# A change to a kernel

A Trainium2 kernel in Tile. Each change is traced through the code before it is run; then its result is given, and at the end why.

## The inputs

From the reference program:

~~~python
kernel_name = 'mk_conv_seq_d2_conv_nhwc256_c2f12c'
~~~

The reference program's inputs, by name, type and shape:

~~~text
x: float32 [4, 64, 64, 256]
L0_conv_Wf: float32 [256, 32]
L0_conv_bf: float32 [32]
L0_conv_Wg: float32 [256, 32]
L0_conv_bg: float32 [32]
L0_conv_Wh: float32 [256, 128]
L0_conv_bh: float32 [128]
L0_conv_Wo: float32 [128, 256]
L0_conv_bo: float32 [256]
L1_conv_Wq: float32 [256, 256]
L1_conv_Wk: float32 [256, 256]
L1_conv_Wv1: float32 [256, 256]
L1_conv_Wv2: float32 [256, 256]
L1_conv_Wo: float32 [256, 256]
L1_conv_ln_agg_g: float32 [256]
L1_conv_ln_agg_b: float32 [256]
L1_conv_W1: float32 [256, 512]
L1_conv_b1: float32 [512]
L1_conv_W2: float32 [512, 256]
L1_conv_b2: float32 [256]
L1_conv_ln_out_g: float32 [256]
L1_conv_ln_out_b: float32 [256]
~~~

## The kernel

This version passes the check below. Parts that the changes do not touch are left out, as marked.

~~~python
import math
from contextlib import ExitStack
import concourse.bass as bass
import concourse.tile as tile
from concourse import mybir
from concourse.bass import ts
from concourse.masks import make_identity
from concourse._compat import with_exitstack
F32 = mybir.dt.float32
BF16 = mybir.dt.bfloat16
AF = mybir.ActivationFunctionType
ALU = mybir.AluOpType
AX = mybir.AxisListType
P = 128
C = 256
CQK = 32
T = 4096
N = 64
D = 32
NPAIR = 4
IG = 8
NIG = N // IG
QB = 512
NQB = T // QB
NP = T // 256
NKC = T // P
LN_EPS = 1e-5
@with_exitstack
def attention_then_triangle_kernel(
    ctx: ExitStack,
    tc: tile.TileContext,
    x, Wf, bf, Wg, bg, Wh, bh, Wo0, bo,
    Wq, Wk, Wv1, Wv2, Wo1, lag, lab, W1, b1, W2, b2, log_, lob,
    out,
):
    nc = tc.nc
    NB = x.shape[0]
    xf = x.rearrange("b h w c -> b (h w) c")
    outf = out.rearrange("b h w c -> b (h w) c")
    const = ctx.enter_context(tc.tile_pool(name="const", bufs=1))
    big = ctx.enter_context(tc.tile_pool(name="big", bufs=1))
    work = ctx.enter_context(tc.tile_pool(name="work", bufs=2))
    small = ctx.enter_context(tc.tile_pool(name="small", bufs=3))
    dram = ctx.enter_context(tc.tile_pool(name="dram", bufs=2, space=bass.MemoryType.DRAM))
    psA = ctx.enter_context(tc.tile_pool(name="psA", bufs=2, space=bass.MemoryType.PSUM))
    psB = ctx.enter_context(tc.tile_pool(name="psB", bufs=2, space=bass.MemoryType.PSUM))
    psC = ctx.enter_context(tc.tile_pool(name="psC", bufs=2, space=bass.MemoryType.PSUM))
    def pa(name):
        return psA.tile([P, 2, 512], F32, tag="a", name=name)
    def pb(name):
        return psB.tile([P, 512], F32, tag="b", name=name)
    def pc(name):
        return psC.tile([P, 512], F32, tag="c", name=name)
    def ctile(shape, name):
        return const.tile(shape, F32, tag=name, name=name)
    scale1 = 1.0 / math.sqrt(D)
    nc.scalar.preload_act_table_set("natural_log_exp_and_others")
    ident = ctile([P, P], "ident")
    make_identity(nc, ident)
    ones_b = const.tile([P, P], BF16, tag="ones", name="ones")
    nc.gpsimd.memset(ones_b, 1.0)
    ones_f = ctile([P, P], "ones_f")
# ... lines 63 to 82 stand in the diff
    wv2_sb = wload(Wv2, "wv2", 2, C)
    w1_sb = wload(W1, "w1", 2, 2 * C)
# ... lines 85 to 105 stand in the diff
    wo1_sb = ctile([P, 2, C], "wo1")
    def load_wo1():
        src = Wo1.rearrange("(q h c d) n -> q d c h n", q=NPAIR, h=2, c=4)
        for pair in range(NPAIR):
# ... lines 110 to 180 stand in the diff
            nc.vector.tensor_reduce(m, mx, AX.X, ALU.max)
            ps = pb("row")
            for n in range(4):
                nc.tensor.matmul(
                    ps[:, ts(n, P)], m[:, n : n + 1].to_broadcast([P, P]), ident, start=True, stop=True
                )
            row = work.tile([P, QB], BF16, tag="attP", name="row")
            nc.scalar.mul(row, ps, -1.0)
            return row
        def pieces(qb):
            mx = small.tile([P, 4, 8], F32, tag="mx", name="mx", bufs=2)
            return mx, [(qb * 4 + n, t) for n in range(4) for t in range(8)]
        row = {}
        if safe:
            mx, todo = pieces(0)
            for qc, t in todo:
                max_piece(qc, t, mx)
            row[0] = max_row(mx)
        e, o_ps, esum, oT, ends = {}, {}, {}, {}, {}
        def scores(g):
            qb, k = divmod(g, 8)
            tt, n = divmod(k, 4)
            s_ps = [pa("s") for _ in range(2)]
            for r in range(4):
                rows = slice(32 * r, 32 * r + 32)
                nc.tensor.matmul(
                    s_ps[r // 2][:, r % 2, :], fT[rows, tt, ts(n, P)], gT[rows, ts(qb, QB)],
                    start=True, stop=not safe,
                )
            for r in range(4 if safe else 0):
                one = slice(32 * r, 32 * r + 1)
                nc.tensor.matmul(
                    s_ps[r // 2][:, r % 2, :], ones_b[one, :], row[qb][one, :], start=False, stop=True
                )
            e[g] = work.tile([P, 4, QB], F32, tag="k8", name="e")
            for j in range(2):
                nc.scalar.activation(e[g][:, 2 * j : 2 * j + 2, :], s_ps[j], AF.Exp)
        def values(g):
            qb, k = divmod(g, 8)
            tt, n = divmod(k, 4)
            if k == 0:
                o_ps[qb] = pc("o")
                esum[qb] = work.tile([P, 4, QB], F32, tag="Rp", name="esum")
# ... lines 224 to 230 stand in the diff
                nc.vector.tensor_copy(esum[qb], es)
            else:
                nc.vector.tensor_tensor(esum[qb], esum[qb], es, ALU.add)
            if k == 7:
                for w in (2, 1):
                    nc.vector.tensor_tensor(
                        esum[qb][:, 0:w, :], esum[qb][:, 0:w, :], esum[qb][:, w : 2 * w, :], ALU.add
                    )
        def norm(qb):
            den, part = pb("den"), esum.pop(qb)[:, 0, :]
            nc.tensor.matmul(den, ones_f, part, start=True, stop=True)
            rec = work.tile([P, QB], F32, tag="es", name="rec0")
            nc.vector.reciprocal(rec, den)
            oT[qb] = work.tile([P, QB], F32, tag="hT", name="oT")
            nc.vector.tensor_tensor(oT[qb], o_ps.pop(qb), rec, ALU.mult)
            ends[qb] = ((den, ALU.min), (part, ALU.max))
        def bounds(qb):
            for j, (t, op) in enumerate(ends.pop(qb)):
# ... lines 249 to 272 stand in the diff
                    ps.rearrange("p (i o l) -> p i o l", o=2, l=32), scale1,
                )
                queue.dma_start(
                    out=io["q"][rows, :, ts(qb, 8), :].rearrange("c o i l -> c o (i l)"),
                    in_=st.rearrange("p (o x) -> p o x", o=2),
                )
                return
            nc.scalar.copy(st, ps)
            if name == "k":
                queue.dma_start(out=io["k"][rows, col], in_=st)
            else:
                queue.dma_start(
# ... lines 285 to 299 stand in the diff
                in_=st.rearrange("p (n c) -> p n c", n=2),
            )
        parts = [
            [norm, bounds],
            [output],
            [lambda qb: proj(qb, "q", 0)],
            [lambda qb: proj(qb, "k", 0), lambda qb: proj(qb, "v2", 0)],
            [lambda qb: proj1(qb, 0)],
            [lambda qb: proj1(qb, 1), lambda qb: proj(qb, "q", 1)],
# ... lines 309 to 339 stand in the diff
            self.b, self.io, self.safe = b, io, safe
# ... lines 341 to 361 stand in the diff
                self.S[pair] = big.tile([P, N, N], F32, tag="S", name="S", bufs=2)
            qk = self.qk[pair]
            q = qk[:, 0, :].rearrange("p (i l) -> p l i", l=32)
            k = qk[:, 1, :].rearrange("p (l j) -> p l j", j=N)
            sp = pa("sp").rearrange("p o (l i) -> p o l i", i=N)
            for n in range(8):
                for h in range(2):
                    for lh in range(2):
                        rows = slice(64 * lh + 32 * h, 64 * lh + 32 * h + 32)
                        nc.tensor.matmul(
                            sp[ts(h, 64), lh, n, :], k[rows, u * 8 + n, :], q[rows, u * 8 + n, :],
                            start=True, stop=True,
                        )
            self.sp = (pair, u, sp)
        def take_scores(self):
            pair, u, sp = self.sp
            for lh in range(2):
                l0 = lh * 32 + u * 8
                nc.scalar.activation(
                    self.S[pair][:, :, l0 : l0 + 8].rearrange("p i l -> p l i"), sp[:, lh],
                    AF.Copy if self.safe else AF.Exp,
                )
        def sums(self, step):
            pair, ig = divmod(step, NIG)
            rows = self.S[pair][:, ts(ig, IG), :]
            if self.safe:
                nmx = small.tile([P, IG], F32, tag="mxl", name="mxl")
                nc.vector.tensor_reduce(nmx, rows, AX.X, ALU.max, negate=True)
                den = small.tile([P, IG], F32, tag="den", name="den")
                for i in range(IG):
                    nc.scalar.activation(rows[:, i, :], rows[:, i, :], AF.Exp, bias=nmx[:, i : i + 1])
# ... lines 393 to 398 left out
        def weights(self, step):
            rows, rec = self.rec
            self.e = work.tile([P, IG, N], F32, tag="es", name="es")
            for i in range(IG):
                nc.scalar.mul(self.e[:, i, :], rows[:, i, :], rec[:, i : i + 1])
# ... lines 404 to 407 left out
        def turn(self, step):
            att = pc("att").rearrange("p (n x) -> p n x", n=4)
            for n in range(4):
                nc.tensor.transpose(
                    att[:, n, :], self.e[:, 2 * n : 2 * n + 2, :].rearrange("p i l -> p (i l)"), ident
                )
            k = self.npool(step)
            attP = work.tile([P, 3, N], F32, tag="attP", name="attP")
            nc.scalar.copy(attP[:, 0:k, :], att.rearrange("p n (h j) -> p (n h) j", h=2)[:, 8 - k : 8, :])
            self.att[step] = (att, attP)
        def fetch_v1(self, step):
            if step >= NSTEP:
                return
            pair, ig = divmod(step, NIG)
            self.v1[step] = work.tile([P, 4, 2 * D], F32, tag="v1c", name="v1c")
            nc.sync.dma_start(
                out=self.v1[step],
                in_=self.io["v1"][ts(ig, 512), ts(pair, 64)].rearrange("(n p) c -> p n c", p=P),
            )
        def stationary(self, step):
            w, v1 = wsel[step % 2], self.v1.pop(step)
            for i2 in range(2):
                half = slice(64 * i2, 64 * i2 + 64)
                for h in range(2):
                    c0 = 32 * h + 8 * i2
                    nc.scalar.copy(
                        w[half, :, :, c0 : c0 + 8], v1[half, :, ts(h, D)].rearrange("p n (c d) -> p n c d", d=8)
                    )
# ... lines 436 to 439 left out
        def product(self, step, m):
# ... lines 441 to 443 left out
            if m >= 8 - k:
                R = work.tile([P, D, N], F32, tag="Rp", name="Rp")
                eng, src = nc.gpsimd, attP[:, m - 8 + k, :]
            else:
                R = work.tile([P, D, N], F32, tag="R", name="R", bufs=3)
                eng, src = nc.vector, att[:, n, ts(h, 64)]
            v2 = self.v2[step // NIG]
            eng.tensor_tensor(R, src.unsqueeze(1).to_broadcast([P, D, N]), v2[:, h], ALU.mult)
            self.R[m] = R
        def accumulate(self, step, m):
# ... lines 454 to 456 left out
            acc, w, R = self.acc[n // 2], wsel[step % 2], self.R.pop(m)
# ... lines 458 to 466 left out
        def store(self, step):
            pair, ig = divmod(step, NIG)
# ... lines 469 to 475 left out
    class Tokens:
        def __init__(self):
            self.ios = []
            self.h, self.hT, self.hid, self.z, self.zp, self.hps = {}, {}, {}, {}, {}, {}
            self.mv = self.rs = None
        def load(self, tt):
            b, t = divmod(tt, NP)
            if b >= len(self.ios):
                return
            io = self.ios[b]
            self.A = work.tile([P, 2, 4, N], F32, tag="A", name="A", bufs=1)
            for c in range(2):
                for o in range(2):
                    nc.sync.dma_start(out=self.A[:, c, o : 4 : 2, :], in_=io["a"][ts(c, P), o, ts(t, 2), :])
            self.yc = work.tile([P, 2, 256], F32, tag="yc", name="yc", bufs=1)
            nc.sync.dma_start(out=self.yc, in_=io["y"][:, ts(t, 256)].rearrange("(c p) t -> p c t", p=P))
        def heads(self, tt, n, psum=pb):
            if n == 0:
                self.hps[tt] = psum("hp").rearrange("p (n c) -> p n c", n=2)
            hp = self.hps[tt]
            for cc in range(2):
                nc.tensor.matmul(
                    hp[:, n, :], self.A[:, cc, ts(n, 2), :].rearrange("p i j -> p (i j)"), wo1_sb[:, cc, :],
                    start=(cc == 0), stop=False,
                )
            for cc in range(2):
                nc.tensor.matmul(
                    hp[:, n, ts(cc, P)], self.yc[:, cc, ts(n, P)], ident, start=False, stop=(cc == 1)
                )
        def stats(self, src, k):
            if self.mv is None:
                self.mv = small.tile([P, 4, 2], F32, tag="mv", name="mv")
            for n in range(2):
                st = small.tile([P, 6], F32, tag="st", name="st")
                nc.vector.bn_stats(st, src[:, n, :])
                nc.vector.bn_aggr(self.mv[:, k + n, :], st)
        def stats_a(self, tt):
            self.stats(self.hps[tt], 0)
# ... lines 514 to 517 left out
        def roots(self, k0, k1):
            ln = small.tile([P, 4], F32, tag="ln", name="ln")
            nc.scalar.activation(ln[:, k0:k1], self.mv[:, k0:k1, 1], AF.Ln, bias=eps_t)
            self.rs = small.tile([P, 4], F32, tag="rs", name="rs")
            nc.scalar.activation(self.rs[:, k0:k1], ln[:, k0:k1], AF.Exp, scale=-0.5)
        def polish(self, k0, k1, eng):
            mv, rs = self.mv[:, k0:k1], self.rs[:, k0:k1]
            t = small.tile([P, 2, 4], F32, tag="nt", name="nt")
            t0, t1 = t[:, 0, k0:k1], t[:, 1, k0:k1]
# ... lines 527 to 536 left out
        def affine(self, dst, src, k):
            for n in range(2):
                nc.scalar.activation(
                    dst[:, n, :], src[:, n, :], AF.Identity,
                    bias=self.rn[:, 1, k + n : k + n + 1], scale=self.rn[:, 0, k + n : k + n + 1],
                )
        def affine_a(self, tt):
            self.h[tt] = work.tile([P, 2, C], F32, tag="h", name="h", bufs=1)
            self.affine(self.h[tt], self.hps.pop(tt), 0)
        def affine_o(self, tt):
            self.affine(self.z[tt], self.z[tt], 2)
        def turn(self, tt):
            h = self.h[tt]
            tp = pb("htp").rearrange("p (c t) -> p c t", c=2)
            for cc in range(2):
                for n in range(2):
                    nc.tensor.transpose(tp[:, cc, ts(n, P)], h[:, n, ts(cc, P)], ident)
            hT = work.tile([P, 2, 256], F32, tag="hT", name="hT")
            for cc in range(2):
                nc.scalar.activation(
                    hT[:, cc, :], tp[:, cc, :], AF.Identity, bias=lab_sb[:, cc : cc + 1], scale=lag_sb[:, cc : cc + 1]
                )
            self.hT[tt] = hT
        def residue(self, tt):
            h = self.h.pop(tt)
            z = self.z[tt] = work.tile([P, 2, C], F32, tag="s4", name="z")
            nc.gpsimd.tensor_tensor(z, h, lag_bc.unsqueeze(1).to_broadcast([P, 2, C]), ALU.mult)
            nc.gpsimd.tensor_tensor(z, z, lb2_bc.unsqueeze(1).to_broadcast([P, 2, C]), ALU.add)
        def hidden(self, tt, fc, wide=False):
            if fc == 0:
                self.hid[tt] = work.tile([P, 4, 256], F32, tag="hid", name="hid", bufs=1)
            if wide and fc == 0:
                self.wide = pa("mp").rearrange("p o (f t) -> p o f t", f=2)
            if fc % 2 == 0:
                self.mp = self.wide[:, fc // 2] if wide else pb("mp").rearrange("p (f t) -> p f t", f=2)
            for cc in range(2):
                nc.tensor.matmul(
                    self.mp[:, fc % 2, :], w1_sb[:, cc, ts(fc, P)], self.hT[tt][:, cc, :],
                    start=(cc == 0), stop=(cc == 1),
                )
            return self.mp
        def rectify(self, tt, fc, mp):
            nc.scalar.activation(
                self.hid[tt][:, fc, :], mp[:, fc % 2, :], AF.Relu, bias=b1_sb[:, fc : fc + 1]
            )
# ... lines 582 to 589 left out
        def finish(self, tt, eng=nc.gpsimd):
# ... lines 591 to 595 left out
        def alone(self, t0, t1):
            V = nc.vector
            for n in range(2):
                self.heads(t0 + 1, n, psum=pc)
            self.load(t0 + 2)
            self.stats_a(t0 + 1)
            self.roots(0, 2)
            self.polish(0, 2, V)
            for tt in range(t0, t1):
                one, two, before = tt + 1 < t1, tt + 2 < t1, tt > t0
                if before:
                    mps = [self.hidden(tt, fc, wide=True) for fc in range(4)]
                    for fc in range(4):
                        self.rectify(tt, fc, mps[fc])
                if one:
                    self.affine_a(tt + 1)
# ... lines 612 to 614 left out
                if two:
                    for n in range(2):
                        self.heads(tt + 2, n, psum=pc)
                    self.load(tt + 3)
                if one:
                    self.turn(tt + 1)
                    self.residue(tt + 1)
                for n in range(2):
                    self.outputs(tt, n)
                if two:
                    self.stats_a(tt + 2)
                self.stats_o(tt)
                k0 = 0 if two else 2
                self.roots(k0, 4)
# ... lines 629 to 676 stand in the diff
            more = step + 1 < NSTEP
            now = t0 + step // 2
            nxt = now + 1
# ... lines 680 to 685 stand in the diff
            if step == 1:
                L.fetch_qk(1)
            if scored:
                L.scores(pair + 1, ig // 2)
            if waiting is not None:
                L.take(step - 1, 1, waiting)
                L.store(step - 1)
            if step == 2:
                L.fetch_v2(1)
            if ig == 0 and 0 < pair < NPAIR - 1:
                L.fetch_v2(pair + 1)
            L.fetch_v1(step + 2)
            if scored:
                L.take_scores()
                if ig == 7 and pair + 2 < NPAIR:
                    L.fetch_qk(pair + 2)
            if more and not (scored and ig == NIG - 1):
                L.stationary(step + 1)
            late = scored and ig == NIG - 1
            def next_weights():
                if more:
                    L.sums(step + 1)
                    L.weights(step + 1)
            L.product(step, Q_[0])
            L.product(step, D_[0])
            if odd:
                rest.polish(0 if odd_a else 2, 4, nc.gpsimd)
# ... lines 713 to 718 stand in the diff
                next_weights()
            if odd_a:
                rest.affine_a(nxt)
            if odd:
                rest.affine_o(now)
            if even_a:
                rest.heads(nxt, 1)
                rest.load(nxt + 1)
            L.product(step, Q_[1])
            L.accumulate(step, Q_[0])
            L.product(step, D_[1])
            L.accumulate(step, D_[1])
            if more and not late:
# ... lines 732 to 741 stand in the diff
                next_weights()
            if even:
                rest.outputs(now, 1)
            if k == 3:
                L.product(step, Q_[2])
            if odd_a:
                rest.residue(nxt)
            if odd:
                rest.finish(now)
            if odd_a:
                mps = [rest.hidden(nxt, 0), rest.hidden(nxt, 1)]
# ... lines 753 to 755 left out
            if odd_a:
                rest.rectify(nxt, 0, mps[0])
                rest.rectify(nxt, 1, mps[1])
            L.accumulate(step, Q_[1])
            if odd_a:
                mps = [rest.hidden(nxt, 2), rest.hidden(nxt, 3)]
                rest.rectify(nxt, 2, mps[0])
                rest.rectify(nxt, 3, mps[1])
            if more and late:
                L.turn(step + 1)
            L.product(step, D_[4])
            if k == 3:
                L.accumulate(step, Q_[2])
            L.accumulate(step, D_[4])
            if k == 2:
                L.product(step, D_[5])
                L.accumulate(step, D_[5])
            if even:
# ... lines 774 to 795 stand in the diff
    nc.vector.tensor_reduce(lim[:, 0:1], flat, AX.X, ALU.min)
    nc.vector.tensor_reduce(lim[:, 1:2], flat, AX.X, ALU.max)
    nc.vector.tensor_scalar(lim[:, 0:1], lim[:, 0:1], 1e-25, None, ALU.is_ge)
    nc.vector.tensor_scalar(lim[:, 1:2], lim[:, 1:2], 1e25, None, ALU.is_le)
    cnt = pb("cnt")
    nc.tensor.matmul(cnt[0:1, 0:1], lim[:, 0:1], lim[:, 1:2], start=True, stop=True)
    bad = small.tile([1, 1], mybir.dt.int32, tag="bad", name="bad", bufs=1)
    nc.vector.tensor_scalar(bad, cnt[0:1, 0:1], float(P), None, ALU.is_lt)
    flag = nc.values_load(bad[0:1, 0:1], min_val=0, max_val=1)
    with tc.If(flag > 0):
        run(safe=True)
# ... lines 807 to 813 left out
def kernel(**inputs):
# ... lines 815 to 821 left out
    for name in _INS:
        a = _np.ascontiguousarray(inputs[name])
        arrays[f"in_{name}_dram"] = a
        args.append(nc.dram_tensor(f"in_{name}_dram", a.shape, _mybir.dt.from_np(a.dtype), kind="ExternalInput").ap())
    for i, (shape, dtype) in enumerate(_OUTS):
        dt = _mybir.dt.from_np(_np.dtype(dtype))
        args.append(nc.dram_tensor(f"out_{i}_dram", shape, dt, kind="ExternalOutput").ap())
# ... lines 829 to 833 left out
~~~

## The check

Each version is built for the chip and then run in the instruction-level simulator with its race detector on. The run must end, and the outputs must be finite and agree with the reference within bounds. A version can fail by a data race, a semaphore race, a deadlock, NaN or inf, wrong values, a read of memory that it has not written, or a refusal by the build. The simulator fills memory that was never written with NaN and refuses most reads of bytes that still belong to an earlier tile. Tile gives a tile its slot at its first write; tiles of one tag take their slots in the order in which the code first writes them, while other ready work may be reordered; a deadlock over slots is found when the kernel is built.

## Change 1, to the kernel above

~~~diff
--- before.py
+++ after.py
@@ -63,20 +63,28 @@
     nc.gpsimd.memset(ones_f, 1.0)
     eps_t = ctile([P, 1], "eps")
     nc.gpsimd.memset(eps_t, LN_EPS)
-    def wload(src, name, kc, n):
+    def wload(src, name, kc, n, queue=nc.gpsimd):
         w = ctile([P, kc, n], name)
-        nc.scalar.dma_start(out=w, in_=src.rearrange("(c p) n -> p c n", p=P))
+        queue.dma_start(out=w, in_=src.rearrange("(c p) n -> p c n", p=P))
         return w
-    wf_sb = wload(Wf, "wf", 2, CQK)
     wg_sb = ctile([P, 2, P], "wg")
     bias_f = ctile([P, 1], "bias_f")
     bias_g = ctile([P, 1], "bias_g")
     for r in range(4):
         nc.scalar.dma_start(out=wg_sb[:, :, ts(r, CQK)], in_=Wg.rearrange("(c p) n -> p c n", p=P))
-        for bt, bsrc in ((bias_f, bf), (bias_g, bg)):
-            nc.scalar.dma_start(out=bt[ts(r, CQK), :], in_=bsrc.rearrange("(n o) -> n o", o=1))
-    wh_sb = wload(Wh, "wh", 2, 128)
+    wh_sb = wload(Wh, "wh", 2, 128, nc.scalar)
+    for r in range(4):
+        nc.scalar.dma_start(out=bias_g[ts(r, CQK), :], in_=bg.rearrange("(n o) -> n o", o=1))
+    wf_sb = wload(Wf, "wf", 2, CQK, nc.scalar)
+    for r in range(4):
+        nc.scalar.dma_start(out=bias_f[ts(r, CQK), :], in_=bf.rearrange("(n o) -> n o", o=1))
+    def column(src, n, name):
+        t = ctile([P, n], name)
+        nc.gpsimd.dma_start(out=t, in_=src.rearrange("(c p) -> p c", p=P))
+        return t
     wo0_sb = wload(Wo0, "wo0", 1, C)
+    bo_sb = column(bo, 2, "bo_sb")
+    bh_sb = column(bh, 1, "bh_sb")
     wq_sb = wload(Wq, "wq", 2, C)
     wk_sb = wload(Wk, "wk", 2, C)
     wv1_sb = wload(Wv1, "wv1", 2, C)
@@ -85,21 +93,15 @@
     w2_sb = wload(W2, "w2", 4, C)
     def brow(src, n, name):
         t = ctile([P, n], name)
-        nc.scalar.dma_start(out=t, in_=src.partition_broadcast(P))
+        nc.gpsimd.dma_start(out=t, in_=src.partition_broadcast(P))
         return t
-    bh_bc = brow(bh, 128, "bh_bc")
     lag_bc = brow(lag, C, "lag_bc")
     lb2_bc = brow(lab, C, "lb2_bc")
     log_bc = brow(log_, C, "log_bc")
     lob_bc = brow(lob, C, "lob_bc")
     b2_bc = work.tile([P, C], F32, tag="hT", name="b2_bc")
-    nc.scalar.dma_start(out=b2_bc, in_=b2.partition_broadcast(P))
+    nc.gpsimd.dma_start(out=b2_bc, in_=b2.partition_broadcast(P))
     nc.gpsimd.tensor_tensor(lb2_bc, lb2_bc, b2_bc, ALU.add)
-    def column(src, n, name):
-        t = ctile([P, n], name)
-        nc.scalar.dma_start(out=t, in_=src.rearrange("(c p) -> p c", p=P))
-        return t
-    bo_sb = column(bo, 2, "bo_sb")
     lag_sb = column(lag, 2, "lag_sb")
     lab_sb = column(lab, 2, "lab_sb")
     b1_sb = column(b1, 4, "b1_sb")
@@ -110,71 +112,173 @@
             for d in range(8):
                 p0 = 64 * (pair % 2) + 8 * d
                 nc.sync.dma_start(out=wo1_sb[p0 : p0 + 8, pair // 2, :], in_=src[pair, d])
+    def fold_bias():
+        ps = pb("fold")
+        for cc in range(2):
+            nc.tensor.matmul(ps[:, cc : cc + 1], wo0_sb[:, 0, ts(cc, P)], bh_sb, start=True, stop=True)
+        nc.vector.tensor_tensor(bo_sb, bo_sb, ps[:, 0:2], ALU.add)
     dens = ctile([P, NB, 256 + 16], "dens")
     wsel = [ctile([P, 4, 4, 48], f"wsel{n}") for n in range(2)]
     for t in wsel:
         nc.gpsimd.memset(t, 0.0)
-    def layer0(b, safe, rest):
-        yT = [big.tile([P, T], F32, tag="S", name="yT", bufs=2) for _ in range(2)]
-        gT = big.tile([P, T], F32, tag="v2", name="gT", bufs=2)
-        fgB = big.tile([P, 4 * 1024], F32, tag="qk", name="fgB")
-        gB = fgB[:, 0:2048].bitcast(BF16)
-        fB = fgB[:, 2048:2560].bitcast(BF16).rearrange("p (t k) -> p t k", t=2)
-        fT = fgB[:, 3072:4096].rearrange("p (t k) -> p t k", t=2)
-        v = big.tile([P, NKC, P], F32, tag="v2", name="v", bufs=2)
+    class Front:
+        def alloc(self, name):
+            if name == "g":
+                self.gT = big.tile([P, T], F32, tag="v2", name="gT", bufs=2)
+            elif name == "f":
+                self.fT = work.tile([P, 2, 512], F32, tag="hid", name="fT", bufs=1)
+            elif name == "lo":
+                lo = big.tile([P, 4096], F32, tag="qk", name="vlo")
+                self.fB = lo[:, 2048:2560].bitcast(BF16).rearrange("p (t k) -> p t k", t=2)
+                self.v = [lo[:, 0:2048].rearrange("p (n d) -> p n d", d=P)]
+            elif name == "hi":
+                hi = big.tile([P, 4096], F32, tag="v2", name="vhi", bufs=2)
+                self.gB = hi[:, 2048:4096].bitcast(BF16)
+                self.v.append(hi[:, 0:2048].rearrange("p (n d) -> p n d", d=P))
+            else:
+                if name == "x0":
+                    self.yT = []
+                self.yT.append(big.tile([P, T], F32, tag="S", name="yT", bufs=2))
+        def reduced(self):
+            for q in range(8):
+                nc.gpsimd.tensor_copy(self.gB[:, ts(q, 512)], self.gT[:, ts(q, 512)])
+            nc.gpsimd.tensor_copy(self.fB, self.fT)
+    def front0(b):
+        F = Front()
+        for name in ("x0", "x1", "g", "f", "lo", "hi"):
+            F.alloc(name)
+        xt = {}
+        def turned(q):
+            if q % 2 == 0:
+                xt[q // 2] = work.tile([P, 8, C], F32, tag="R", name="xt", bufs=3)
+            t = xt[q // 2][:, q % 2 * 4 : q % 2 * 4 + 4, :]
+            nc.sync.dma_start(out=t, in_=xf[b, ts(q, 512), :].rearrange("(n p) c -> p n c", p=P))
+            tp = pa("tp")
+            for cc in range(2):
+                for n in range(4):
+                    nc.tensor.transpose(tp[:, cc, ts(n, P)], t[:, n, ts(cc, P)], ident)
+            nc.scalar.copy(F.yT[0][:, ts(q, 512)], tp[:, 0, :])
+            nc.vector.tensor_copy(F.yT[1][:, ts(q, 512)], tp[:, 1, :])
+        turned(0)
+        for q in range(8):
+            if q < 7:
+                turned(q + 1)
+            col = ts(q, 512)
+            ps = pb("g")
+            for cc in range(2):
+                nc.tensor.matmul(ps, wg_sb[:, cc, :], F.yT[cc][:, col], start=(cc == 0), stop=(cc == 1))
+            nc.scalar.activation(F.gT[:, col], ps, AF.Identity, bias=bias_g)
+            ps = pc("vp")
+            for n in range(4):
+                for cc in range(2):
+                    nc.tensor.matmul(
+                        ps[:, ts(n, P)], F.yT[cc][:, ts(q * 4 + n, P)], wh_sb[:, cc, :],
+                        start=(cc == 0), stop=(cc == 1),
+                    )
+            nc.vector.tensor_copy(
+                F.v[q // 4][:, q % 4 * 4 : q % 4 * 4 + 4, :], ps.rearrange("p (n d) -> p n d", n=4)
+            )
+            if q % 4 == 3:
+                tt = q // 4
+                ps = pb("f")
+                for cc in range(2):
+                    for r in range(4):
+                        nc.tensor.matmul(
+                            ps[32 * r : 32 * r + 32, :], wf_sb[:, cc, :], F.yT[cc][:, ts(tt * 4 + r, QB)],
+                            start=(cc == 0), stop=(cc == 1),
+                        )
+                nc.scalar.activation(F.fT[:, tt, :], ps, AF.Identity, bias=bias_f)
+        return F
+    class Ahead:
+        def __init__(self):
+            shapes = {"x": [C, T], "v": [P, NKC, P], "g": [CQK, T], "f": [2, P, 512]}
+            self.d = {
+                b: {n: dram.tile(sh, F32, tag="ah" + n, name="ah" + n, bufs=NB - 1) for n, sh in shapes.items()}
+                for b in range(1, NB)
+            }
+            self.n = 8 * (NB - 1)
+        def load(self, s):
+            if s < self.n:
+                self.x = work.tile([P, 4, C], F32, tag="hid", name="xin", bufs=1)
+                nc.sync.dma_start(
+                    out=self.x, in_=xf[1 + s // 8, ts(s % 8, 512), :].rearrange("(n p) c -> p n c", p=P)
+                )
+        def turned(self, s):
+            self.xT = []
+            col = ts(s % 8, 512)
+            for cc in range(2):
+                tp = pb("tp")
+                for n in range(4):
+                    nc.tensor.transpose(tp[:, ts(n, P)], self.x[:, n, ts(cc, P)], ident)
+                t = work.tile([P, 512], F32, tag="hT", name="xT")
+                self.xT.append(t)
+                nc.scalar.copy(t, tp)
+                nc.sync.dma_start(out=self.d[1 + s // 8]["x"][ts(cc, P), col], in_=t)
+        def values(self, s):
+            ps = pb("vp")
+            for n in range(4):
+                for cc in range(2):
+                    nc.tensor.matmul(
+                        ps[:, ts(n, P)], self.xT[cc][:, ts(n, P)], wh_sb[:, cc, :],
+                        start=(cc == 0), stop=(cc == 1),
+                    )
+            t = work.tile([P, 4, P], F32, tag="s4", name="va")
+            nc.scalar.copy(t, ps.rearrange("p (n d) -> p n d", n=4))
+            nc.sync.dma_start(out=self.d[1 + s // 8]["v"][:, s % 8 * 4 : s % 8 * 4 + 4, :], in_=t)
+        def factors(self, s):
+            ps = pb("gf").rearrange("p (w t) -> p w t", w=4)
+            for w, wt in enumerate((wg_sb, wf_sb)):
+                for cc in range(2):
+                    for n in range(4):
+                        nc.tensor.matmul(
+                            ps[32 * n : 32 * n + 32, w, :], wt[:, cc, 0:CQK], self.xT[cc][:, ts(n, P)],
+                            start=(cc == 0), stop=(cc == 1),
+                        )
+            t = work.tile([P, 2, C], F32, tag="h", name="gf", bufs=1)
+            d, q = self.d[1 + s // 8], s % 8
+            dst = (d["g"][:, ts(q, 512)], d["f"][q // 4, ts(q % 4, CQK), :])
+            for w, bias in enumerate((bias_g, bias_f)):
+                nc.scalar.activation(t[:, w, 0:P], ps[:, w, :], AF.Identity, bias=bias)
+                nc.sync.dma_start(
+                    out=dst[w].rearrange("c (n t) -> n c t", n=4),
+                    in_=t[:, w, 0:P].rearrange("(n c) t -> n c t", n=4),
+                )
+        def fetch(self, F, b, step):
+            d = self.d[b]
+            if step == 24:
+                F.alloc("g")
+            if 24 <= step < 28:
+                nc.sync.dma_start(out=F.gT[ts(step - 24, CQK), :], in_=d["g"])
+            if step == 28:
+                F.alloc("lo")
+                nc.sync.dma_start(out=F.v[0], in_=d["v"][:, 0:16, :])
+            if step == 29:
+                F.alloc("x0")
+            if 29 <= step < 31:
+                half = ts(step - 29, T // 2)
+                nc.sync.dma_start(out=F.yT[0][:, half], in_=d["x"][0:P, half])
+            if step == 31:
+                F.alloc("f")
+                for tt in range(2):
+                    nc.sync.dma_start(out=F.fT[:, tt, :], in_=d["f"][tt])
+            if step == 32:
+                F.alloc("hi")
+                nc.sync.dma_start(out=F.v[1], in_=d["v"][:, 16:32, :])
+                F.alloc("x1")
+                nc.sync.dma_start(out=F.yT[1], in_=d["x"][P : 2 * P, :])
+    def layer0(b, F, safe, rest):
+        yT, gT, fT = F.yT, F.gT, F.fT
+        if safe:
+            F.reduced()
         io = {n: dram.tile([C, T], F32, tag=n, name=n) for n in ("k", "y")}
         io["q"] = dram.tile([C, 2, N, 32], F32, tag="q", name="q")
         io["v2"] = dram.tile([N, C, N], F32, tag="v2", name="v2d")
         io["v1"] = dram.tile([T, C], F32, tag="v1", name="v1d")
-        for c8 in range(4):
-            xt = work.tile([P, 8, C], F32, tag="R", name="xt", bufs=3)
-            nc.sync.dma_start(
-                out=xt, in_=xf[b, ts(c8, 1024), :].rearrange("(n p) c -> p n c", p=P)
-            )
-            for q in range(2):
-                for cc in range(2):
-                    tp = pb("tp")
-                    for n in range(4):
-                        nc.tensor.transpose(tp[:, ts(n, P)], xt[:, q * 4 + n, ts(cc, P)], ident)
-                    nc.any.tensor_copy(yT[cc][:, ts(c8 * 2 + q, 512)], tp)
-            for q in range(2):
-                col = ts(c8 * 2 + q, 512)
-                ps = pb("g")
-                for cc in range(2):
-                    nc.tensor.matmul(ps, wg_sb[:, cc, :], yT[cc][:, col], start=(cc == 0), stop=(cc == 1))
-                nc.scalar.activation(gT[:, col], ps, AF.Identity, bias=bias_g)
-                if safe:
-                    nc.gpsimd.tensor_copy(gB[:, col], gT[:, col])
-                ps = pb("vp")
-                for n in range(4):
-                    tok = (c8 * 2 + q) * 4 + n
-                    for cc in range(2):
-                        nc.tensor.matmul(
-                            ps[:, ts(n, P)], yT[cc][:, ts(tok, P)], wh_sb[:, cc, :],
-                            start=(cc == 0), stop=(cc == 1),
-                        )
-                nc.vector.tensor_tensor(
-                    v[:, (c8 * 2 + q) * 4 : (c8 * 2 + q) * 4 + 4, :],
-                    ps.rearrange("p (n d) -> p n d", n=4),
-                    bh_bc.unsqueeze(1).to_broadcast([P, 4, P]),
-                    ALU.add,
-                )
-            if c8 % 2 == 1:
-                tt = c8 // 2
-                ps = pb("f")
-                for cc in range(2):
-                    for r in range(4):
-                        nc.tensor.matmul(
-                            ps[32 * r : 32 * r + 32, :], wf_sb[:, cc, :], yT[cc][:, ts(tt * 4 + r, QB)],
-                            start=(cc == 0), stop=(cc == 1),
-                        )
-                nc.scalar.activation(fT[:, tt, :], ps, AF.Identity, bias=bias_f)
-                if safe:
-                    nc.gpsimd.tensor_copy(fB[:, tt, :], fT[:, tt, :])
+        L = Layer1(b, io, safe)
         def max_piece(qc, t, mx):
             rows = slice(32 * (t % 4), 32 * (t % 4) + 32)
             ps = pb("mxp")
-            nc.tensor.matmul(ps, gB[rows, ts(qc, P)], fB[rows, t // 4, :], start=True, stop=True)
+            nc.tensor.matmul(ps, F.gB[rows, ts(qc, P)], F.fB[rows, t // 4, :], start=True, stop=True)
             nc.vector.tensor_reduce(mx[:, qc % 4, t : t + 1], ps, AX.X, ALU.max)
         def max_row(mx):
             m = small.tile([P, 4], F32, tag="m", name="m")
@@ -224,7 +328,7 @@
             es = e.pop(g)
             for r in range(4):
                 nc.tensor.matmul(
-                    o_ps[qb], v[:, (tt * 4 + r) * 4 + n, :], es[:, r, :],
+                    o_ps[qb], F.v[tt][:, r * 4 + n, :], es[:, r, :],
                     start=(k == 0 and r == 0), stop=(k == 7 and r == 3),
                 )
             if k == 0:
@@ -249,24 +353,25 @@
                 if not safe:
                     c0 = 256 + 2 * qb + j
                     nc.vector.tensor_reduce(dens[:, b, c0 : c0 + 1], t, AX.X, op)
-        def output(qb):
+        def output(qb, ps=None):
             col = ts(qb, QB)
             o = oT.pop(qb)
             for cc in range(2):
-                y_ps = pb("y")
+                y_ps = pb("y") if ps is None else ps[:, cc, :]
                 nc.tensor.matmul(y_ps, wo0_sb[:, 0, ts(cc, P)], o, start=True, stop=True)
                 nc.vector.scalar_tensor_tensor(
                     yT[cc][:, col], y_ps, bo_sb[:, cc : cc + 1], yT[cc][:, col], ALU.add, ALU.add
                 )
                 nc.sync.dma_start(out=io["y"][ts(cc, P), col], in_=yT[cc][:, col])
-        def proj(qb, name, m, queue=nc.sync):
-            col = ts(qb, QB)
+        def staged(st):
+            return work.tile([P, 512], F32, tag="st", name="st", bufs=3) if st is None else st
+        def proj(qb, name, m, ps=None, st=None, queue=nc.sync):
+            col, rows = ts(qb, QB), ts(m, P)
             w = {"q": wq_sb, "k": wk_sb, "v2": wv2_sb}[name]
-            ps = pb("proj")
+            ps = pb("proj") if ps is None else ps
             for cc in range(2):
-                nc.tensor.matmul(ps, w[:, cc, ts(m, P)], yT[cc][:, col], start=(cc == 0), stop=(cc == 1))
-            st = work.tile([P, 512], F32, tag="st", name="st", bufs=3)
-            rows = ts(m, P)
+                nc.tensor.matmul(ps, w[:, cc, rows], yT[cc][:, col], start=(cc == 0), stop=(cc == 1))
+            st = staged(st)
             if name == "q":
                 nc.scalar.mul(
                     st.rearrange("p (o i l) -> p i o l", o=2, l=32),
@@ -285,15 +390,15 @@
                     out=io["v2"][ts(qb, 8), rows, :].rearrange("l c j -> c l j"),
                     in_=st.rearrange("p (l j) -> p l j", j=N),
                 )
-        def proj1(qb, m, queue=nc.sync):
-            ps = pb("v1p")
+        def proj1(qb, m, ps=None, st=None, queue=nc.sync):
+            ps = pb("v1p") if ps is None else ps
             for n in range(2):
                 for cc in range(2):
                     nc.tensor.matmul(
                         ps[:, ts(n, C)], yT[cc][:, ts(qb * 4 + m * 2 + n, P)], wv1_sb[:, cc, :],
                         start=(cc == 0), stop=(cc == 1),
                     )
-            st = work.tile([P, 512], F32, tag="st", name="st", bufs=3)
+            st = staged(st)
             nc.scalar.copy(st, ps)
             queue.dma_start(
                 out=io["v1"][ts(qb * 2 + m, 256), :].rearrange("(n p) c -> p n c", p=P),
@@ -309,31 +414,74 @@
             [lambda qb: proj(qb, "k", 1)],
             [lambda qb: proj(qb, "v2", 1)],
         ]
-        with tc.manual_schedule():
-            scores(0)
-            for g in range(8 * NQB):
-                qb, k = divmod(g, 8)
-                if safe and k == 0 and qb + 1 < NQB:
-                    mx, todo = pieces(qb + 1)
-                    for qc, t in todo:
-                        max_piece(qc, t, mx)
-                    row[qb + 1] = max_row(mx)
-                if g + 1 < 8 * NQB:
-                    scores(g + 1)
-                values(g)
-                if qb > 0:
-                    for part in parts[k]:
-                        part(qb - 1)
-                if g == 8 * NQB - 4 and b > 0:
+        last = NQB - 1
+        scores(0)
+        for g in range(8 * NQB):
+            qb, k = divmod(g, 8)
+            if safe and k == 0 and qb + 1 < NQB:
+                mx, todo = pieces(qb + 1)
+                for qc, t in todo:
+                    max_piece(qc, t, mx)
+                row[qb + 1] = max_row(mx)
+            if g + 1 < 8 * NQB:
+                scores(g + 1)
+            values(g)
+            if qb > 0 and not (qb == last and k >= 6):
+                for part in parts[k]:
+                    part(qb - 1)
+            if qb == last and k == 3:
+                L.fetch_v1(0)
+                L.fetch_v1(1)
+            if qb == last and k == 5:
+                if b > 0:
                     rest.load(NP * (b - 1))
-        last = NQB - 1
-        return io, {
-            "norm": lambda: norm(last),
-            "bounds": lambda: bounds(last),
-            "output": lambda: output(last),
-            "proj": lambda name, m, queue=nc.sync: proj(last, name, m, queue),
-            "proj1": lambda m, queue=nc.sync: proj1(last, m, queue),
-        }
+                L.fetch_qk(0, 0)
+        L.fetch_v2(0, 0)
+        old, t0 = b > 0, NP * (b - 1)
+        norm(last)
+        if old:
+            for n in range(2):
+                rest.heads(t0, n, psum=pc)
+            rest.stats_a(t0)
+            rest.roots(0, 2)
+            rest.polish(0, 2, nc.gpsimd)
+        stage = [work.tile([P, 4, QB], F32, tag="R", name="stage", bufs=3) for _ in range(3)]
+        two = pa("proj2")
+        proj(last - 1, "k", 1, two[:, 0, :], stage[0][:, 0, :])
+        proj(last - 1, "v2", 1, two[:, 1, :], stage[0][:, 1, :])
+        output(last, pa("y2"))
+        bounds(last)
+        if old:
+            rest.affine_a(t0)
+            rest.turn(t0)
+        two = pa("proj2")
+        proj(last, "q", 0, two[:, 0, :], stage[0][:, 2, :])
+        proj(last, "k", 0, two[:, 1, :], stage[0][:, 3, :])
+        L.fetch_qk(0, 1)
+        if old:
+            rest.load(t0 + 1)
+            rest.residue(t0)
+            mps = [rest.hidden(t0, fc, wide=True) for fc in range(4)]
+            for fc in range(4):
+                rest.rectify(t0, fc, mps[fc])
+        proj(last, "v2", 0, None, stage[1][:, 0, :], nc.scalar)
+        L.fetch_v2(0, 1)
+        proj1(last, 0, None, stage[1][:, 1, :], nc.scalar)
+        more = [
+            lambda: proj1(last, 1, None, stage[1][:, 2, :], nc.scalar),
+            lambda: proj(last, "q", 1, None, stage[1][:, 3, :], nc.scalar),
+            lambda: proj(last, "k", 1, None, stage[2][:, 0, :], nc.scalar),
+            lambda: proj(last, "v2", 1, None, stage[2][:, 1, :], nc.scalar),
+        ]
+        for u in range(4):
+            L.scores(0, u)
+            L.take_scores()
+            more[u]()
+        L.sums(0)
+        L.weights(0)
+        L.turn(0)
+        L.stationary(0)
+        return L
     NSTEP = NPAIR * NIG
     class Layer1:
         def __init__(self, b, io, safe):
@@ -341,21 +489,32 @@
             self.aT = dram.tile([C, 2, N // 2, N], F32, tag="aT", name="aT")
             io["a"] = self.aT
             self.S, self.v2, self.qk, self.v1, self.att, self.ao = {}, {}, {}, {}, {}, {}
-        def fetch_qk(self, pair):
-            io = self.io
-            qk = self.qk[pair] = big.tile([P, 2, 2048], F32, tag="qk", name="qk")
+        def fetch_qk(self, pair, part=None):
+            io, rows = self.io, ts(pair, 64)
+            if part != 1:
+                self.qk[pair] = big.tile([P, 2, 2048], F32, tag="qk", name="qk")
+            qk = self.qk[pair]
+            i0, i1 = ((0, 56), (56, 64))[part] if part is not None else (0, 64)
             for lh in range(2):
                 half = slice(64 * lh, 64 * lh + 64)
                 nc.sync.dma_start(
-                    out=qk[half, 0, :], in_=io["q"][ts(pair, 64), lh, :, :].rearrange("c i l -> c (i l)")
-                )
-                nc.sync.dma_start(out=qk[half, 1, :], in_=io["k"][ts(pair, 64), ts(lh, 2048)])
-        def fetch_v2(self, pair):
-            v2 = self.v2[pair] = big.tile([P, 2, D, N], F32, tag="v2", name="v2", bufs=2)
+                    out=qk[half, 0, 32 * i0 : 32 * i1],
+                    in_=io["q"][rows, lh, i0:i1, :].rearrange("c i l -> c (i l)"),
+                )
+                a, e = max(i0 - 32 * lh, 0) * N, min(i1 - 32 * lh, 32) * N
+                if a < e:
+                    nc.sync.dma_start(
+                        out=qk[half, 1, a:e], in_=io["k"][rows, 2048 * lh + a : 2048 * lh + e]
+                    )
+        def fetch_v2(self, pair, part=None):
+            if part != 1:
+                self.v2[pair] = big.tile([P, 2, D, N], F32, tag="v2", name="v2", bufs=2)
+            v2 = self.v2[pair].rearrange("p h d j -> p (h d j)")
+            l0, l1 = ((0, 56), (56, 64))[part] if part is not None else (0, 64)
             for i2 in range(2):
                 nc.sync.dma_start(
-                    out=v2[64 * i2 : 64 * i2 + 64, :, :, :].rearrange("l h d j -> l (h d j)"),
-                    in_=self.io["v2"][:, ts(pair, 64), :].rearrange("l c j -> l (c j)"),
+                    out=v2[64 * i2 + l0 : 64 * i2 + l1, :],
+                    in_=self.io["v2"][l0:l1, ts(pair, 64), :].rearrange("l c j -> l (c j)"),
                 )
         def scores(self, pair, u):
             if u == 0:
@@ -629,48 +788,12 @@
                 self.polish(k0, 4, V)
             self.affine_o(t1 - 1)
             self.finish(t1 - 1, V)
-    def run_layer1(b, io, closing, safe, rest):
-        L = Layer1(b, io, safe)
+    def run_layer1(b, L, rest, ahead, F):
         old = b > 0
         t0 = NP * (b - 1)
         t1 = NP * b + (b == NB - 1)
-        closing["norm"]()
-        if old:
-            for n in range(2):
-                rest.heads(t0, n, psum=pc)
-            rest.stats_a(t0)
-            rest.roots(0, 2)
-            rest.polish(0, 2, nc.gpsimd)
-        closing["output"]()
-        closing["bounds"]()
-        if old:
-            rest.affine_a(t0)
-        for name in ("q", "k"):
-            closing["proj"](name, 0)
-        L.fetch_qk(0)
-        L.fetch_v1(0)
-        if old:
-            rest.turn(t0)
-            rest.residue(t0)
-        for m in range(2):
-            closing["proj1"](m, nc.scalar)
-        closing["proj"]("v2", 0, nc.scalar)
-        L.fetch_v2(0)
-        L.fetch_v1(1)
-        if old:
-            rest.load(t0 + 1)
-            mps = [rest.hidden(t0, fc, wide=True) for fc in range(4)]
-            for fc in range(4):
-                rest.rectify(t0, fc, mps[fc])
-        for name in ("q", "k", "v2"):
-            closing["proj"](name, 1, nc.scalar)
-        for u in range(4):
-            L.scores(0, u)
-            L.take_scores()
-        L.sums(0)
-        L.weights(0)
-        L.turn(0)
-        L.stationary(0)
+        if b == 0:
+            ahead.load(0)
         waiting = None
         for step in range(NSTEP):
             pair, ig = divmod(step, NIG)
@@ -680,6 +803,8 @@
             even, odd = old and step % 2 == 0, old and step % 2 == 1
             even_a, odd_a = even and nxt < t1, odd and nxt < t1
             L.begin(step)
+            if F is not None:
+                ahead.fetch(F, b + 1, step)
             k = L.npool(step)
             D_, Q_ = list(range(8 - k)), list(range(8 - k, 8))
             scored = step % 2 == 1 and pair + 1 < NPAIR
@@ -713,6 +838,10 @@
             if even_a:
                 rest.heads(nxt, 0)
             L.accumulate(step, D_[0])
+            forward = b == 0 and step < ahead.n
+            if forward:
+                ahead.turned(step)
+                ahead.load(step + 1)
             if more and late:
                 L.stationary(step + 1)
             if not late:
@@ -732,10 +861,14 @@
                 L.turn(step + 1)
             if even:
                 rest.outputs(now, 0)
+            if forward:
+                ahead.values(step)
             L.product(step, D_[2])
             L.accumulate(step, D_[2])
             if odd_a:
                 rest.turn(nxt)
+            if forward:
+                ahead.factors(step)
             if even_a:
                 rest.stats_a(nxt)
             if late:
@@ -774,22 +907,26 @@
                 rest.stats_o(now)
                 rest.roots(0 if even_a else 2, 4)
             waiting = L.acc[1]
+        if F is not None:
+            ahead.fetch(F, b + 1, NSTEP)
         L.take(NSTEP - 1, 1, waiting)
         L.store(NSTEP - 1)
     def run(safe):
-        rest = Tokens()
-        for b in range(NB):
-            io, closing = layer0(b, safe, rest)
-            if b == 0 and not safe:
+        rest, ahead = Tokens(), Ahead()
+        with tc.manual_schedule():
+            F = front0(0)
+            if not safe:
                 load_wo1()
-            with tc.manual_schedule():
-                if b == NB - 1:
-                    rest.ios.append(io)
-                run_layer1(b, io, closing, safe, rest)
-                if b < NB - 1:
-                    rest.ios.append(io)
-                else:
-                    rest.alone(NP * b, NP * (b + 1))
+                fold_bias()
+            for b in range(NB):
+                L = layer0(b, F, safe, rest)
+                F = Front() if b + 1 < NB else None
+                if F is None:
+                    rest.ios.append(L.io)
+                run_layer1(b, L, rest, ahead, F)
+                if F is not None:
+                    rest.ios.append(L.io)
+            rest.alone(NP * (NB - 1), NP * NB)
     run(safe=False)
     lim = small.tile([P, 2], F32, tag="lim", name="lim", bufs=1)
     flat = dens.rearrange("p b n -> p (b n)")
~~~

### Trace

1. Hunks in order.
   - Weight loads move between the scalar and gpsimd queues. `bh_bc` becomes `bh_sb`, a column.
   - `fold_bias` uses a `pb` bank and writes `bo_sb`.
   - `Front` splits the old `fgB` and `v`: tags "v2" (gT, vhi), "qk" (vlo), "hid" (fT), "S" (yT x0, x1).
   - `front0` does batch 0. `Ahead` does batches 1.. through DRAM tiles "ah*" and tags "hid", "hT", "s4", "h".
   - `layer0` gets `F`, builds `L`, and holds the former closing work, with `stage` in tag "R" and `more`.
   - `fetch_qk` and `fetch_v2` gain `part`.
   - `run_layer1` loses its preamble and gains the `ahead` calls.
   - `run` puts everything under one `tc.manual_schedule()`.

2. `fold_bias`. Two matmuls write columns 0 and 1 of one bank, each a complete group of one matmul with `start=True`. The second clears only bits, and nothing accumulates later onto column 0. VectorE takes one input from PSUM (`ps[:, 0:2]`) and one from SBUF, which is legal. Softmax weights sum to 1, so adding Wo0ᵀ·bh to `bo` replaces adding `bh` to v. The safe run skips the fold, and `bo_sb` already holds it. Closed by `if not safe:`.

3. `front0` slots. Tag "S" has bufs=2 and takes yT x0 and x1, 16 KiB per partition each. Tag "v2" (bufs=2) takes gT and vhi; "qk" (bufs=1) takes vlo. `xt` is [P,8,C], 8 KiB, in "R" with three slots; four are made and each is dead after its transposes. For q=0, `turned(0)` and `turned(1)` precede the g matmuls on columns 0..511; at q=7 no further `turned` is called. v goes to `F.v[q // 4]`, 16 chunks each. `values` reads `F.v[tt][:, r * 4 + n, :]`, at most index 15, which matches the old (tt*4+r)*4+n.

4. Early fetch of pair 0. At qb=7, k=5, `L.fetch_qk(0, 0)` takes the "qk" slot from vlo. Is vlo still read? `F.v[0]` serves tt=0, so k=0..3, and `values` for k=3 has been issued. In the safe run fB is read by `max_piece` no later than qb=6, k=0. Part 0 reads i 0..55, so q from qb 0..6; q of qb=6, m=0 is stored at k=2 and k of qb=6 at k=3. For the k operand, lh=0 gives 0..2048 and lh=1 gives 0..1536, ending at token 3584 = 7·512. Part 1 gives lh=0 an empty range and lh=1 1536..2048. Complete coverage.

5. `L.fetch_v2(0, 0)` stands after the loop. gT was last read by `scores(63)`, issued at g=62, so the first "v2" slot is releasable. Rows 0..55 are stored by then; the rest come after `proj(last, "v2", 0, ...)`. No objection here.

6. The tail and tag "S". Which slot does S[0] take? `self.S[pair] = big.tile([P, N, N], F32, tag="S", name="S", bufs=2)` is reached at u=0, and its first write is the ScalarE activation in `take_scores`. Both slots belong to yT[0] and yT[1]. The tail is:
   `for u in range(4): L.scores(0, u); L.take_scores(); more[u]()`.
   - u=0: `scores(0,0)` writes `sp` in a `pa` tile; `take_scores` writes S[0], needing the slot of yT[0].
   - then `more[0]` = `proj1(last, 1, ...)`, whose matmul reads `yT[cc][:, ts(qb * 4 + m * 2 + n, P)]` for cc 0 and 1.
   - u=1: `more[1]` is q, m=1. u=2: `more[2]` is k, m=1. u=3: `more[3]` is v2, m=1. Each reads `yT[cc][:, col]` for cc 0 and 1.
   So yT[0] has readers after S[0]'s first write, the last in `more[3]`.

7. Does anything let the write go first, or the readers overtake it? Release of a tile depends on all its accessors, so yT[0] cannot be released before `more[3]`'s matmuls. The two tiles of the tag are both still live and bufs is 2, so no third slot exists. In the written order, ScalarE meets `take_scores` for u=0 before the `nc.scalar.copy(st, ps)` of `more[0]`. In that order those copies stand behind it. On PE, u=2 asks for a third `pa` tile while `sp` of u=0 and u=1 are unread: the `pa` tag has two. `more[2]` also wants a third `pb` tile, while both `pb` tiles wait for copies behind the blocked activation. Hence `more[3]` is never reached, and S[0]'s write waits on it: a cycle.

8. Could scheduling dissolve it? If the scheduler were free, the copies of `more` could pass the blocked activation, and PE could run `more[2]` and `more[3]` before `scores(0, 2)`. But all this stands inside `with tc.manual_schedule():`, which by its name and its use keeps the written order. In the removed code `for name in ("q", "k", "v2"): closing["proj"](name, 1, nc.scalar)` and both `proj1` calls preceded the `for u in range(4)` loop, so the last yT read came before S[0]. That separation is gone.

9. Remaining places. `stage` takes three "R" slots of 8 KiB, all free of xt by then. Step 29 `F.alloc("x0")` follows S[2]'s last read (steps up to 23); x1 comes at 32, after `weights(31)` in step 30. fT in "hid" at step 31 follows `outputs` of step 30, and `nxt < t1` is false at step 31 for b<NB-1, so no `hidden` competes. `ahead.load` uses "hid" only in b=0, after fT's reads in `scores(63)`. xT (two "hT" slots) is read by `values` and `factors` of the same step, before the next `turned`.

10. `factors` stores with `in_=t[:, w, 0:P].rearrange("(n c) t -> n c t", n=4)`, an SBUF-side pattern whose second dim steps whole partitions. The Trainium skill's DMA page warns that such a pattern builds and runs but mis-addresses on the chip, since the partition comes from dim 0 only. Whether the builder merges n and c or the simulator reads them flat is not shown. This is a second, possible fault.

11. `factors` matmuls: four column tiles per bank, each in its own 32-partition quadrant, w in separate columns, groups closed before the next starts. No clash there.

12. Weighing. The cycle in steps 6–7 is in the first batch of the first run and is reached while slots are given out during the build, before any data moves. The DMA pattern of step 10 would come later and is uncertain. The forecast is a deadlock over the "S" slots: S[0] waits for yT[0], which the later `more` projections still read. The residual doubt is whether `manual_schedule` permits reordering past a blocked slot.

Verdict before the run: it deadlocks (chance of passing: 14 in 100).

### Result

The version deadlocked.

~~~text
DeadlockException: Deadlock detected!
Tile S_1901 (needed by I-1935, InstActivation from kernel.py::539) is waiting for a slot of tag 'S' (without tag= or offset=, a tile's tag is its name) of pool 'big' (bufs=2); all of that tag's slots are held by yT_164, yT_165.
Tile sp_1984 (needed by I-1985, InstMatmult from kernel.py::530) is waiting for a slot of tag 'a' of pool 'psA' (bufs=2); all of that tag's slots are held by sp_1902, sp_1944.
Tile v1c_2090 (needed by I-2091, InstDMACopy from kernel.py::582) is waiting for a slot of tag 'v1c' (without tag= or offset=, a tile's tag is its name) of pool 'work' (bufs=2); all of that tag's slots are held by v1c_1765, v1c_1767.
If the tiles on a line above must be live at the same time, raise bufs= for their tag or give some of them another tag.
  line 966, in kernel: with _tile.TileContext(nc) as tc:
~~~

## Trying a fix

Steps 6 and 7 found it: S_1901 waits behind yT_164 and yT_165, read by later `more` calls; sp_1984 is u=2's third `sp`, v1c_2090 follows from the stall. All `more` projections must precede S[0]. Step 10's partition-stepping DMA is split as well.

~~~diff
--- before.py
+++ after.py
@@ -240,8 +240,6 @@
             for w, bias in enumerate((bias_g, bias_f)):
                 nc.scalar.activation(t[:, w, 0:P], ps[:, w, :], AF.Identity, bias=bias)
-                nc.sync.dma_start(
-                    out=dst[w].rearrange("c (n t) -> n c t", n=4),
-                    in_=t[:, w, 0:P].rearrange("(n c) t -> n c t", n=4),
-                )
+                for n in range(4):
+                    nc.sync.dma_start(out=dst[w][:, ts(n, P)], in_=t[ts(n, CQK), w, 0:P])
         def fetch(self, F, b, step):
             d = self.d[b]
@@ -474,8 +472,9 @@
             lambda: proj(last, "v2", 1, None, stage[2][:, 1, :], nc.scalar),
         ]
+        for project in more:
+            project()
         for u in range(4):
             L.scores(0, u)
             L.take_scores()
-            more[u]()
         L.sums(0)
         L.weights(0)
~~~

With all four projections ahead of the loop, no yT reader follows S[0]'s first write, so both S slots can be released. Their copies free the two `pb` banks in turn, and `stage` keeps its three slots. The four DMAs cover partitions 32n to 32n+31 and columns 128n to 128n+127, each with partitions in dim 0. The residual risk is a further fault in the long new code, such as the `hid` order for a large NB or left-out lines. Chance of passing: 77 in 100.

The patched version passed the check.

The run confirms that with the `more` loop ahead of `L.scores(0, u)` the build ends and the check passes; the patched version was not run on a chip. The patch cures the deadlock but gives up the interleaving of these projections with the scores. "must precede S[0]" is too strong: their yT reads must only be able to run without waiting on that write. The matmuls of `more[0]` and `more[1]` stand before the stopped I-1985 on TensorE and could run; those of `more[2]` and `more[3]` stand behind it. A separate home for the last block's output, such as `stage[2]`'s unused quarters, is another place to mend. No run tested the DMA split alone.

## Why change 1 failed

Two rules decide: a tile gets its slot at its first write, as printed with the check, and a slot comes free only after the last access to the tile that holds it. With every slot of the tag held, readers written behind that first write close a cycle if each of the holding tiles has one that cannot run until the write has. Here the matmuls of `more[2]` and `more[3]` stand on TensorE behind the first write of sp_1984, which needs a slot of tag 'a'; that slot comes free only after the activation that waits for S_1901. Before the change every `closing` projection preceded the `for u in range(4)` loop, so the last yT read came before the first write of S.

On a chip. The build stops while the instructions are being ordered, so no program exists and nothing reaches a chip.

The trace in hindsight. The forecast was right, by the right cause; steps 6 and 7 decided it. One false step: 11, "groups closed before the next starts". In `factors` the loop over n lies inside the loop over cc, so four groups stand open at once, one in each quadrant; only within a quadrant does w=0 close before w=1. Step 8 took `manual_schedule` to keep written order from its name and its use, a guess that the result bears out. Step 9's `outputs` rests on left-out lines. Step 10's DMA source pattern was never run: the build of the failing version stopped first, and the patched version takes `t[ts(n, CQK), w, 0:P]`, which keeps the partitions in dim 0.

To carry over. When a change under `manual_schedule` interleaves old work with the first write of a new tile, list every later reader of the tiles that hold that tag's slots. At least one of those tiles must have no reader that waits, through its engine's order or through another tag's slots, on that write; putting each reader before the write is the simple way to make sure of it.
